# A change to a kernel

A Trainium2 kernel in raw Bass. Each change is traced through the code before it is run; then its result is given, and at the end why.

## The inputs

From the reference program:

~~~python
kernel_name = 'mk_adaln_ffn_d2_seqx_r4_9d24b6'
~~~

The reference program's inputs, by name, type and shape:

~~~text
x: float32 [128, 64, 1024]
itok_B_0_15: int32 [128]
itok_B_6_15: int32 [128]
L0_cond_weights: float32 [16, 64, 64]
L0_ffn_Wq: float32 [64, 1024]
L0_ffn_Wr: float32 [48, 64]
L0_ffn_aux_keys: float32 [256, 64]
L0_ffn_aux_values: float32 [256, 1024]
L0_ffn_Wvd: float32 [64, 1024]
L0_ffn_Wvu: float32 [1024, 64]
L0_ffn_Wu1: float32 [256, 1024]
L0_ffn_bu1: float32 [256]
L0_ffn_Wu2: float32 [1, 256]
L0_ffn_bu2: float32 [1]
L0_ffn_gate_w1: float32 []
L0_ffn_gate_bias: float32 []
L0_ffn_log_rel: float32 [256]
L1_cond_base_weight: float32 [1024, 1024]
L1_cond_base_bias: float32 [1024]
L1_cond_lora_A_w: float32 [32, 16, 1024]
L1_cond_lora_B_w: float32 [32, 1024, 16]
L1_ffn_W_base: float32 [1024, 1024]
L1_ffn_b_base: float32 [1024]
L1_ffn_enc0: float32 [32, 1024]
L1_ffn_enc1: float32 [8, 1024]
L1_ffn_coefs0: float32 [3, 1024, 32]
L1_ffn_coefs1: float32 [3, 1024, 8]
L1_ffn_mask0: bool [3, 1024, 32]
L1_ffn_mask1: bool [3, 1024, 8]
~~~

## The kernel

This version passes the check below. Parts that the changes do not touch are left out, as marked.

~~~python
from contextlib import ExitStack
import numpy as np
import concourse.bass as bass
from concourse import mybir
F32 = mybir.dt.float32
F32R = mybir.dt.float32r
I32 = mybir.dt.int32
U8 = mybir.dt.uint8
ALU = mybir.AluOpType
ACT = mybir.ActivationFunctionType
AX = mybir.AxisListType
P = 128
BATCH, CH, HID = 128, 64, 1024
NT = BATCH * CH // P
KC = HID // P
HALF = HID // 2
NCOND = 16
NLORA, RANK = 32, 16
NUNC = HID // 4
BOT = 64
RDIM = 48
NSLOT = 256
RENC = 40
NEXP = 3
GRP = RANK
NUG, NQG = NUNC // GRP, BOT // GRP
HQW = NUNC + BOT
PAW = HQW + 2 * RANK
LBLK = NLORA * RANK // P
# ... lines 30 to 36 stand in the diff
def product3(pe, out, a_hi, a_lo, b_hi, b_lo, start, stop, skip=False):
    pe.matmul(out, a_hi, b_hi, start=start, stop=False, skip_group_check=skip)
    pe.matmul(out, a_hi, b_lo, start=False, stop=False, skip_group_check=skip)
# ... lines 40 to 44 left out
def known_positive(count):
    return not isinstance(count, int) or count > 0
def build(nc, t):
    with ExitStack() as top:
        def sem(name):
            return top.enter_context(nc.semaphore(name))
        def tile(stack, name, shape, dt=F32, side="left"):
            return stack.enter_context(nc.sbuf_tensor(name, shape, dt, side=side))
        t["w_kinds"] = nc.dram_tensor("w_kinds", (NCOND, CH, 4, CH), F32, kind="Internal").ap()
        t["a_split"] = nc.dram_tensor("a_split", (NLORA, P, 2, KC, RANK), F32, kind="Internal").ap()
# ... lines 55 to 71 stand in the diff
        v = {}
        for name, shape, dt in (
            ("v_x", [P, 2, HID], F32), ("v_hi", [P, 2, HID], F32R), ("v_lo", [P, 2, HID], F32R),
# ... lines 75 to 83 left out
        k_hi, k_lo = setup_block(nc, t, g, v, pair, sem, tile, kstack)
        m_hi = tile(top, "m_hi", [P, KC, HID], F32R, side="right")
        m_lo = tile(top, "m_lo", [P, KC, HID], F32R, side="right")
        fold_block(nc, t, g, v, pair, sem, tile, k_hi, k_lo, m_hi, m_lo)
        kstack.close()
        vstack.close()
        main_block(nc, t, g, pair, sem, tile, m_hi, m_lo)
def var_load(sp, t, g, v, n, slot):
# ... lines 92 to 102 left out
    sp.dma_start(v["v_x"][:, s, :], bass.AP(t["x"].tensor, x_off, [[HID, P], [1, HID]])
                 ).then_inc(v["x_loaded"][s], 16)
    if known_positive(used):
        sp.wait_ge(v["v_mm_done"], used)
    for b in range(2):
        src = bass.AP(t["w_kinds"].tensor, offs[b], [[4 * CH, CH], [CH, 2], [1, CH]])
# ... lines 109 to 120 left out
    pool.tensor_tensor(v["v_lo"][:, s, :], v["v_x"][:, s, :], f(v["v_hi"][:, s, :]),
                       ALU.subtract).then_inc(v["v_lo_ready"], 1)
def var_mm(pe, v, n, slot):
# ... lines 124 to 130 left out
    for h in range(2):
        c = slice(h * HALF, (h + 1) * HALF)
        last = product3(pe, out[:, c], w_hi, w_lo, v["v_hi"][:, s, c], v["v_lo"][:, s, c], True, True)
# ... lines 134 to 136 left out
def var_stats(dve, spacer, g, v, n, slot):
# ... lines 138 to 148 left out
    dve.tensor_copy(g["var"][:, bass.ds(n, 1)], v["v_mv"][:, s, 1:2]).then_inc(v["v_var_ready"], 1)
def setup_block(nc, t, g, v, pair, sem, tile, kstack):
    with ExitStack() as right, ExitStack() as early:
# ... lines 152 to 175 left out
        logrel_lo = tile(early, "logrel_lo", [1, 2 * NSLOT], F32R)
        early.close()
# ... lines 178 to 184 stand in the diff
                 "logrel_split").split()
        s = {n: sem(n) for n in names}
        small = pair[3][:, 0:HALF]
        wa_bank = pair[3][:, HALF:HID]
        kpair = pair[2:4]
        with nc.Block() as block:
            @block.sync
            def _(sp):
                sp.dma_start(w_raw[:], t["cond_w"]).then_inc(s["w_in"], 16)
                sp.dma_start(g["ident"][:], t["ident"]).then_inc(s["w_in"], 16)
                for name in ("cond_ids", "lora_ids"):
                    sp.dma_start(g[name][:], t[name]).then_inc(s["ids_in"], 16)
                sp.dma_start(v["v_x"][:, 0, :], bass.AP(t["x"].tensor, 0, [[HID, P], [1, HID]])
                             ).then_inc(v["x_loaded"][0], 16)
                sp.dma_start(v["v_x"][:, 1, :], bass.AP(t["x"].tensor, P * HID, [[HID, P], [1, HID]])
                             ).then_inc(v["x_loaded"][1], 16)
                sp.wait_ge(s["w_kinds_ready"], 1)
                sp.dma_start(t["w_kinds"].rearrange("n c k d -> c n k d"), f(w_kinds[:])
                             ).then_inc(s["w_stored"], 16)
                sp.wait_ge(s["ids_in"], 32)
                sp.wait_ge(s["w_stored"], 16)
                sp.wait_ge(s["zeroed"], 1)
                for n in range(VAR_A):
# ... lines 208 to 212 left out
                    for b in range(2):
                        off = sp.snap(ids[b] * (CH * 4 * CH))
                        src = bass.AP(t["w_kinds"].tensor, off, [[4 * CH, CH], [CH, 2], [1, CH]])
# ... lines 216 to 301 left out
            def _(pe):
# ... lines 303 to 309 left out
                for c in range(LBLK):
                    pe.wait_ge(s["wvu_split"], 1)
                    pe.wait_ge(s["a_split_ready"], c + 1)
                    for k in range(KC):
                        last = product3(pe, wa_bank[:, c * P:(c + 1) * P],
# ... lines 315 to 321 left out
                for b in range(2):
                    for k in range(KC):
                        last = pe.matmul(small[:, b * BOT:(b + 1) * BOT], av_t[:, k, b * P:(b + 1) * P],
# ... lines 325 to 328 left out
                for h in range(2):
                    for k in range(KC):
                        last = pe.matmul(pair[2][0:RENC, h * HALF:(h + 1) * HALF],
# ... lines 332 to 339 left out
                for k in range(KC):
                    if k >= 2:
                        pe.wait_ge(s["k_sum_ready"], k - 1)
                    for h in range(2):
                        c = slice(h * HALF, (h + 1) * HALF)
                        e = slice(k * P, (k + 1) * P)
                        last = product3(pe, kpair[k % 2][:, c], enc_hi[:, e], enc_lo[:, e],
# ... lines 347 to 350 left out
            def _(dve):
                spacer = g["spacer"][:]
                chain = [0]
                def link(ins):
                    chain[0] += 1
                    ins.then_inc(s["s_chain"], 1)
                    dve.wait_ge(s["s_chain"], chain[0])
                dve.wait_ge(s["w_in"], 32)
                id_b = g["ident"][0:CH, 0:CH].unsqueeze(1).broadcast_to([CH, NCOND, CH])
                dve.tensor_tensor(w_plus[:], w_raw[:], id_b, ALU.add).then_inc(s["w_plus_ready"], 1)
# ... lines 361 to 380 left out
                dve.wait_ge(s["wa_mm_done"], LBLK)
# ... lines 382 to 389 left out
                dve.scalar_tensor_tensor(cs_lo[:], pair[2][0:RENC, :], 0.5, f(cs_hi[:]), ALU.mult,
                                         ALU.subtract).then_inc(s["cs_split"], 1)
# ... lines 392 to 398 left out
def fold_block(nc, t, g, v, pair, sem, tile, k_hi, k_lo, m_hi, m_lo):
    with ExitStack() as st:
        blk_raw = tile(st, "blk_raw", [P, KC, P])
        blk_hi = tile(st, "blk_hi", [P, 2, KC, P], F32R)
        blk_lo = tile(st, "blk_lo", [P, 2, KC, P], F32R)
# ... lines 404 to 426 stand in the diff
                        sp.wait_ge(s["blo_ready"], b if isinstance(b, int) else split)
                    sp.dma_start(blk_raw[:], bass.AP(t["left_blocks"].tensor, off, [[HID, P], [P, KC], [1, P]])
                                 ).then_inc(s["raw_loaded"], 16)
                def var_loads(b):
# ... lines 431 to 441 stand in the diff
                    act.wait_ge(s["raw_loaded"], b * 16 + 16)
                    act.copy(blk_hi[:, i], blk_raw[:]).then_inc(s["bhi_ready"], 1)
                def row_hi(b, q):
                    var_hi(act, v, b * per + (VAR_A + q), q % per)
                def one(b, i, evac, last=False):
                    row_hi(b, 1)
                    row_hi(b, 2)
                    if not last:
                        block_hi(b + 1, 1 - i)
                    row_hi(b, 3)
                    if not last:
                        row_hi(b, 4)
                    act.wait_ge(s["blk_done"], b + 1)
# ... lines 455 to 481 stand in the diff
                    var_lo(pool, v, b * per + (VAR_A + q), q % per)
                def split(b, i):
                    ready = b + 1 if isinstance(b, int) else pool.snap(b + 1)
                    pool.wait_ge(s["bhi_ready"], ready)
                    pool.tensor_tensor(blk_lo[:, i], blk_raw[:], f(blk_hi[:, i]), ALU.subtract
                                       ).then_inc(s["blo_ready"], 1)
                def one(b, i, last=False):
                    row_lo(b, 1)
                    row_lo(b, 2)
                    if not last:
                        split(b + 1, 1 - i)
                    row_lo(b, 3)
                    if not last:
# ... lines 495 to 522 stand in the diff
                    for q in range(per):
                        h, k0 = q // 2, (q % 2) * (KC // 2)
# ... lines 525 to 608 stand in the diff
        for name, shape, dt in (
            ("narrow", [P, 2 + NUG + NQG + 2, 2, KC, GRP], F32R),
            ("xt", [P, 2, HID], F32), ("xt_hi", [P, 2, HID], F32R), ("xt_lo", [P, 2, HID], F32R),
# ... lines 612 to 620 left out
            ("arg", [P, NUNC], F32), ("th", [P, NUNC], F32), ("gelu", [P, NUNC], F32), ("dot", [P, NUNC], F32),
            ("bu1", [P, NUNC], F32), ("wu2", [P, NUNC], F32),
# ... lines 623 to 628 stand in the diff
            return b["out_sb"][:].rearrange("p a (g c) -> p (a g) c", c=KC * GRP)
        def wq_raw(half):
            return b[("probs", "logits")[half]][:].rearrange("p (g c) -> p g c", c=KC * GRP)
        def wu_groups(part):
            return b["narrow"][:, 2:2 + NUG, part].rearrange("p g k r -> p g (k r)")
# ... lines 634 to 636 left out
        col = b["col"]
# ... lines 638 to 643 left out
        out_ps = pair[0]
        pm_ps = pair[1]
        pa_ps = pair[2][:, 0:HALF]
        mix_ps = pair[2][:, HALF:HID]
        score_ps = pair[3][:, 0:HALF]
# ... lines 649 to 656 stand in the diff
                 "ltanh_ready unc_ready clip_ready scaled_ready unorm_ready gtanh_ready gate_ready gated_ready "
                 "qt_ready top8_ready rest_ready penalty_ready logits_ready negmax_ready exp_ready rsum_ready "
                 "scale_ready et_ready uhi_ready u_split ut_ready hm_ready hhi_ready h_ready out_ready").split()
        s = {n: sem("m_" + n) for n in names}
        LPT = 16 * 12
# ... lines 662 to 674 stand in the diff
                    if known_positive(split):
                        sp.wait_ge(s["xlo_ready"], split)
                    sp.dma_start(b["xt"][:, p, :], bass.AP(t["x_t"].tensor, off, [[HID, P], [1, HID]])
                                 ).then_inc(loaded["xt"][p], 16)
                def load_picked(i, p):
                    used = sp.snap(i - 1) if not isinstance(i, int) else i - 1
                    cond = [sp.value_load(g["cond_ids"][:, bass.ds(i * 2 + n, 1)], min_val=0,
                                          max_val=NCOND - 1) for n in range(2)]
                    lora = [sp.value_load(g["lora_ids"][:, bass.ds(i * 2 + n, 1)], min_val=0,
                                          max_val=NLORA - 1) for n in range(2)]
                    w_off = [sp.snap(c * (CH * 4 * CH)) for c in cond]
                    a_off = [sp.snap(c * (P * 2 * KC * RANK)) for c in lora]
                    wa_off = [sp.snap(c * (P * 2 * RANK)) for c in lora]
                    bk_off = [sp.snap(c * (RANK * HID)) for c in lora]
                    if known_positive(used):
                        sp.wait_ge(s["out_done"], used)
                    done = loaded["lora"][p]
                    for n in range(2):
                        rows = slice(n * CH, (n + 1) * CH)
                        sp.dma_start(f(b["bd"][rows, p, :, rows]),
                                     bass.AP(t["w_kinds"].tensor, w_off[n], [[4 * CH, CH], [CH, 4], [1, CH]])
                                     ).then_inc(done, 16)
                        sp.dma_start(f(b["narrow"][:, A_GROUP[p] + n]),
                                     bass.AP(t["a_split"].tensor, a_off[n], [[2 * KC * RANK, P], [1, 2 * KC * RANK]])
                                     ).then_inc(done, 16)
                        sp.dma_start(f(b["wa"][:, p, :, n, :]),
                                     bass.AP(t["wa_split"].tensor, wa_off[n], [[2 * RANK, P], [RANK, 2], [1, RANK]])
                                     ).then_inc(done, 16)
                        bk_h = bass.AP(t["bk_hi"].tensor, bk_off[n], [[HID, RANK], [1, HID]])
                        bk_l = bass.AP(t["bk_lo"].tensor, bk_off[n], [[HID, RANK], [1, HID]])
                        for base, dst, src in ((BOT, "rhs_b", bk_h), (BOT + 2 * RANK, "rhs_b", bk_h),
                                               (0, "rhs_c", bk_l)):
                            r0 = base + n * RANK
                            sp.dma_start(f(b[dst][r0:r0 + RANK, p, :]), src).then_inc(done, 16)
                def store(j, p):
                    off = sp.snap(j * (P * HID)) if not isinstance(j, int) else j * P * HID
                    ready = sp.snap(j + 1) if not isinstance(j, int) else j + 1
# ... lines 712 to 724 stand in the diff
                    i = j * 2 + 2
                    load_x(i + 1, 1)
                    load_picked(i, 0)
# ... lines 728 to 738 left out
                for p in range(2):
                    sp.wait_ge(moved[p], 16 * (NT // 2 + 1))
# ... lines 741 to 750 left out
            def has_old(n):
                return not isinstance(n, int) or n > 0
            def arrived(n, p, each):
# ... lines 754 to 773 stand in the diff
                        act.wait_ge(s["s1b_done"], n)
                        act.copy(b["pm_hi"][:, 0:HALF], pm_ps[:, 0:HALF]).then_inc(s["pm_hi0_ready"], 1)
                        act.copy(b["pm_hi"][:, HALF:], pm_ps[:, HALF:]).then_inc(s["pm_hi1_ready"], 1)
                        act.wait_ge(s["ut_done"], n)
                        act.copy(b["lhs_a"][:], misc_ps[:, 0:P])
                        act.copy(b["lhs_b"][0:BOT, :], misc_ps[0:BOT, 0:P]).then_inc(s["ut_ready"], 1)
                    if has_new(n):
                        act.wait_ge(s["s1a_done"], n + 1)
                        act.copy(b["pa_hi"][:, p, :], pa_ps[:, 0:PAW]).then_inc(s["pa_hi_ready"], 1)
                    if not isinstance(n, int) or n + 1 < NT:
                        split_x(n + 1, 1 - p)
                    if has_old(n):
                        act.wait_ge(s["out_done"], n)
                        act.wait_ge(moved[1 - p], arrived(n - 1, 1 - p, 16))
                        act.copy(b["out_sb"][:, 1 - p, :], out_ps[:]).then_inc(s["out_ready"], 1)
                    if has_new(n):
                        act.wait_ge(s["qt_done"], n + 1)
                        act.copy(b["q_a"][:], misc_ps[:, 0:P])
                        act.copy(b["q_b"][0:BOT, :], misc_ps[0:BOT, 0:P]).then_inc(s["qt_ready"], 1)
# ... lines 793 to 802 left out
                        act.copy(b["e_t"][:].rearrange("p c n -> p (c n)"), misc_ps[:, P:3 * P]
                                 ).then_inc(s["et_ready"], 1)
# ... lines 805 to 810 stand in the diff
                        act.wait_ge(s["unorm_ready"], n + 1)
                        act.activation(c1(GTANH), c1(UNORM), ACT.Tanh, scale=b["gates"][:, 4:5],
                                       bias=b["gates"][:, 5:6]).then_inc(s["gtanh_ready"], 1)
                steps(act, step)
# ... lines 815 to 823 stand in the diff
                    pool.tensor_tensor(b["xt_lo"][:, p, :], b["xt"][:, p, :], f(b["xt_hi"][:, p, :]),
                                       ALU.subtract).then_inc(s["xlo_ready"], 1)
                split_x(0, 0)
                def step(n, p):
                    if not isinstance(n, int) or n + 1 < NT:
                        split_x(n + 1, 1 - p)
# ... lines 830 to 836 stand in the diff
                        last = product3(pe, out_ps[:, c], g["wvu_hi"][:, k, :], g["wvu_lo"][:, k, :],
                                        m_hi[:, k, c], m_lo[:, k, c], k == 0, k == KC - 1)
                last.then_inc(s["v_mm_ready"], 1)
# ... lines 840 to 847 stand in the diff
                        pe.wait_ge(s["xlo_ready"], n + 1)
                        pe.wait_ge(loaded["lora"][p], arrived(n, p, LPT))
                        if known_positive(n):
                            pe.wait_ge(s["pa_lo_ready"], n)
                    for k in range(KC):
                        if has_new(n):
# ... lines 854 to 856 left out
                            n_h, n_l = (b["narrow"][:, g0:g0 + 2 + NUG + NQG, part, k, :] for part in range(2))
                            last = product3(pe, pa_ps[:, 0:PAW], x_h, x_l, n_h, n_l, k == 0, k == KC - 1)
# ... lines 859 to 864 stand in the diff
                            for c in range(2):
                                last = pe.matmul(misc_ps[:, 3 * P:3 * P + BOT], b["e_t"][:, c, :], g["vd"][:, c, :],
                                                 start=(c == 0), stop=(c == 1))
                            last.then_inc(s["u_done"], 1)
                        if k == 4:
                            pe.wait_ge(s["u_split"], n)
                            pe.transpose(misc_ps[:, 0:P], f(b["u_sb"][:]), g["ident"][:]).then_inc(s["ut_done"], 1)
# ... lines 872 to 880 left out
                    if has_old(n):
                        pe.wait_ge(s["pm_lo1_ready"], n)
                        w_h, w_l = b["bd"][:, o, 2, :], b["bd"][:, o, 3, :]
                        cs = [slice(0, HALF), slice(HALF, HID)]
                        for lhs, rhs, start in ((w_h, "pm_hi", True), (w_h, "pm_lo", False), (w_l, "pm_hi", False)):
# ... lines 886 to 892 stand in the diff
                            for c in cs:
                                last = pe.matmul(out_ps[:, c], lhs, rhs[:, c], start=False, stop=end)
                        last.then_inc(s["out_done"], 1)
                    if has_new(n):
# ... lines 897 to 899 left out
                        product3(pe, mix_ps[:, 0:HQW], b["bd"][:, p, 0, :], b["bd"][:, p, 1, :],
                                 b["pa_hi"][:, p, HQ[p]], b["pa_lo"][:, p, HQ[p]],
# ... lines 902 to 907 stand in the diff
                            first, end = k == 0, k == KC - 1
                            for lhs, m, a, z in ((x_h, m_hi, first, False), (x_h, m_lo, False, False),
                                                 (x_l, m_hi, False, end)):
                                for h in range(2):
                                    c = slice(h * HALF, (h + 1) * HALF)
                                    last = pe.matmul(pm_ps[:, c], lhs, m[:, k, c], start=a, stop=z)
                            if end:
                                last.then_inc(s["s1b_done"], 1)
# ... lines 916 to 928 left out
                            if k == 6:
                                pe.wait_ge(s["exp_ready"], n + 1)
                                for c in range(2):
                                    last = pe.transpose(misc_ps[:, (c + 1) * P:(c + 2) * P],
                                                        b["probs"][:, c * P:(c + 1) * P], g["ident"][:])
                                last.then_inc(s["et_done"], 1)
                steps(pe, step)
            @block.vector
            def _(dve):
                spacer = g["spacer"][:]
                chain = [0]
                def link(ins):
                    chain[0] += 1
# ... lines 942 to 956 stand in the diff
                last.then_inc(s["wq_split"], 1)
                dve.wait_ge(s["gate_in"], 16)
                dve.tensor_scalar(b["gates"][:, 3:6], b["gates"][:, 0:3], 0.5, None, ALU.mult
                                  ).then_inc(s["gates_ready"], 1)
                dve.wait_ge(s["va_ready"], 1)
                for p in range(2):
# ... lines 963 to 968 stand in the diff
                        dve.wait_ge(s["pm_hi0_ready"], n)
                        dve.tensor_tensor(b["pm_lo"][:, 0:HALF], pm_ps[:, 0:HALF], f(b["pm_hi"][:, 0:HALF]),
                                          ALU.subtract).then_inc(s["pm_lo0_ready"], 1)
# ... lines 972 to 977 left out
                        dve.scalar_tensor_tensor(b["u_sb"][:, BOT:], u_ps, c1(SCALE), f(b["u_sb"][:, 0:BOT]),
                                                 ALU.mult, ALU.subtract).then_inc(s["u_split"], 1)
                        dve.wait_ge(s["pm_hi1_ready"], n)
                        dve.tensor_tensor(b["pm_lo"][:, HALF:], pm_ps[:, HALF:], f(b["pm_hi"][:, HALF:]),
                                          ALU.subtract).then_inc(s["pm_lo1_ready"], 1)
# ... lines 983 to 986 left out
                        dve.tensor_copy(b["lhs_c"][0:2 * RANK, :], b["hm"][:]).then_inc(s["hhi_ready"], 1)
                        dve.tensor_copy(b["lhs_b"][BOT:BOT + 2 * RANK, :], b["hm"][:])
                        dve.wait_ge(s["hhi_ready"], n)
                        dve.tensor_tensor(b["lhs_b"][BOT + 2 * RANK:, :], b["hm"][:], f(b["lhs_c"][0:2 * RANK, :]),
                                          ALU.subtract).then_inc(s["h_ready"], 1)
                    if has_new(n):
                        dve.wait_ge(s["pa_hi_ready"], n + 1)
                        dve.tensor_tensor(b["pa_lo"][:, p, :], pa_ps[:, 0:PAW], f(b["pa_hi"][:, p, :]),
                                          ALU.subtract).then_inc(s["pa_lo_ready"], 1)
                        q_ps = mix_ps[:, NUNC:NUNC + BOT]
                        dve.wait_ge(s["mixq_done"], n + 1)
                        dve.tensor_copy(b["query"][:, 0:BOT], q_ps).then_inc(s["q_hi_ready"], 1)
# ... lines 999 to 1058 left out
def kernel(**inputs):
# ... lines 1060 to 1068 left out
    lora_b = a["L1_cond_lora_B_w"]
# ... lines 1070 to 1073 left out
    rows = np.broadcast_to
    wvu = chunks(a["L0_ffn_Wvu"])
    data = {
# ... lines 1077 to 1091 left out
        "masks": np.ascontiguousarray(expert(masks)).view(np.int32),
        "enc": np.concatenate([a["L1_ffn_enc0"], a["L1_ffn_enc1"]], axis=0),
# ... lines 1094 to 1101 stand in the diff
        "wq_t": groups(a["L0_ffn_Wq"]),
        "bu1": rows(a["L0_ffn_bu1"].reshape(1, NUNC), (P, NUNC)),
        "wu2": rows(a["L0_ffn_Wu2"].reshape(1, NUNC), (P, NUNC)),
# ... lines 1105 to 1109 left out
    for name, value in data.items():
        value = np.ascontiguousarray(value)
        arrays["in_" + name] = value
        aps[name] = nc.dram_tensor("in_" + name, value.shape, mybir.dt.from_np(value.dtype),
                                   kind="ExternalInput").ap()
# ... lines 1115 to 1118 left out
~~~

## The check

Each version is built for the chip and then run in the instruction-level simulator with its race detector on. The run must end, and the outputs must be finite and agree with the reference within bounds. A version can fail by a data race, a semaphore race, a deadlock, NaN or inf, wrong values, a read of memory that it has not written, or a refusal by the build. The simulator fills memory that was never written with NaN and refuses most reads of bytes that still belong to an earlier tile.

## Change 1, to the kernel above

~~~diff
--- before.py
+++ after.py
@@ -30,7 +30,7 @@
 LPB = NLORA // LBLK
 NEG = -1.0e30
 REPLACED = -3.0e38
-VAR_A, VAR_M, VAR_B = 16, 32, 16
+VAR_A = 16
 TANH_C = 0.7978845608028654
 def f(ap):
     return ap.bitcast(F32)
@@ -55,17 +55,16 @@
         t["wa_split"] = nc.dram_tensor("wa_split", (NLORA, P, 2, RANK), F32, kind="Internal").ap()
         t["bk_hi"] = nc.dram_tensor("bk_hi", (NLORA * RANK, HID), F32, kind="Internal").ap()
         t["bk_lo"] = nc.dram_tensor("bk_lo", (NLORA * RANK, HID), F32, kind="Internal").ap()
-        t["const_split"] = nc.dram_tensor("const_split", (2, HID), F32, kind="Internal").ap()
         pair = [top.enter_context(nc.psum_tensor(f"pair{n}", [P, HID], F32)) for n in range(4)]
         g = {}
         for name, shape, dt in (
-            ("ident", [P, P], F32), ("lora_mask", [2 * RANK, P], F32),
+            ("ident", [P, P], F32), ("ident_r", [P, P], F32R), ("lora_mask", [2 * RANK, P], F32),
             ("ones", [P, P], F32), ("spacer", [1, 1], F32),
             ("cond_ids", [1, BATCH], I32), ("lora_ids", [1, BATCH], I32),
             ("vd", [P, 2, BOT], F32),
             ("wvu_hi", [P, KC, P], F32R), ("wvu_lo", [P, KC, P], F32R),
             ("router_a", [P, 2 * NSLOT], F32R), ("router_b", [P, 2 * NSLOT], F32R),
-            ("var", [P, NT], F32), ("norm_var", [P, NT], F32),
+            ("var", [P, NT], F32), ("norm_var", [P, NT], F32), ("const_part", [P, HID], F32),
         ):
             g[name] = tile(top, name, shape, dt)
         vstack = top.enter_context(ExitStack())
@@ -178,7 +177,7 @@
         k_hi = tile(kstack, "k_hi", [P, KC, HID], F32R)
         k_lo = tile(kstack, "k_lo", [P, KC, HID], F32R)
         names = ("ids_in w_in enc_in coefs_in av_in a_in wvu_in keys_in logrel_in fourier_in wbase_in "
-                 "w_stored a_stored wa_stored logrel_placed s_chain p_chain c_chain zeroed w_plus_ready w_hi_ready w_kinds_ready "
+                 "w_stored a_stored wa_stored logrel_placed s_chain zeroed w_plus_ready w_hi_ready w_kinds_ready "
                  "enc_hi_ready enc_split wvu_hi_ready wvu_split wsum_ready a_hi_ready a_split_ready "
                  "wa_mm_done wa_split_ready vd_mm_done vd_ready wtw_mm_done wtw_ready g_mm_done "
                  "router_ready cs_mm_done cs_hi_ready cs_split k_mm_done k_sum_ready k_hi_ready "
@@ -404,23 +403,18 @@
         bk_hi = tile(st, "bk_hi_sb", [P, HID], F32R)
         bk_lo = tile(st, "bk_lo_sb", [P, HID], F32R)
         bb = tile(st, "bb", [P, KC])
-        b_base = tile(st, "b_base", [1, HID])
-        u = {n: tile(st, "lv_" + n, [P, NT]) for n in ("u", "d", "m", "ln", "num", "log")}
-        col = tile(st, "col", [P, 4])
-        part = v["v_x"]
-        const_hi, const_lo = v["v_hi"], v["v_lo"]
         names = ("raw_loaded bhi_ready blo_ready blk_done evac_hi_ready banks_free bk_stored bias_in "
-                 "f_chain lnu_ready lsum_in mean_done part_ready const_mm_done const_hi_ready "
-                 "const_ready const_stored diag_chain").split()
+                 "part_cleared c_chain").split()
         s = {n: sem(n) for n in names}
         zpair = pair[2:4]
-        NM = KC
-        per = VAR_M // NM
+        NB = LBLK + KC
+        per = (NT - VAR_A) // NB
         with nc.Block() as block:
             @block.sync
             def _(sp):
                 sp.dma_start(bb[:], t["cond_bias"]).then_inc(s["bias_in"], 16)
-                sp.dma_start(b_base[:], t["b_base"]).then_inc(s["bias_in"], 16)
+                sp.wait_ge(s["part_cleared"], 1)
+                sp.dma_start(g["const_part"][0:1, :], t["b_base"]).then_inc(s["bias_in"], 16)
                 def load_block(b):
                     off = b * (P * HID) if isinstance(b, int) else sp.snap(b * (P * HID))
                     if known_positive(b):
@@ -431,11 +425,11 @@
                     for q in range(per):
                         var_load(sp, t, g, v, b * per + (VAR_A + q), q)
                 load_block(0)
-                with sp.Fori(0, NM + LBLK - 1) as b:
+                with sp.Fori(0, NB - 1) as b:
                     split = sp.snap(b + 1)
                     load_block(b + 1)
                     var_loads(b)
-                var_loads(NM + LBLK - 1)
+                var_loads(NB - 1)
             @block.scalar
             def _(act):
                 def block_hi(b, i):
@@ -455,27 +449,31 @@
                     evac(zpair[i])
                 def evac_m(b):
                     def go(z):
-                        act.copy(m_hi[:, bass.ds(b, 1), :].rearrange("p a n -> p (a n)"), z[:]
+                        act.copy(m_hi[:, bass.ds(b - LBLK, 1), :].rearrange("p a n -> p (a n)"), z[:]
                                  ).then_inc(s["evac_hi_ready"], 1)
                     return go
                 def evac_bk(b):
                     def go(z):
-                        if b > NM:
-                            act.wait_ge(s["bk_stored"], (b - NM) * 32)
+                        if b:
+                            act.wait_ge(s["bk_stored"], b * 32)
                         act.copy(bk_hi[:], z[:]).then_inc(s["evac_hi_ready"], 1)
                     return go
+                def store(b):
+                    act.wait_ge(s["banks_free"], b + 3)
+                    for part, src in (("bk_hi", bk_hi), ("bk_lo", bk_lo)):
+                        act.dma_start(t[part][b * P:(b + 1) * P, :], f(src[:])).then_inc(s["bk_stored"], 16)
                 block_hi(0, 0)
                 row_hi(0, 0)
-                with act.Fori(0, NM // 2) as j:
-                    b = j * 2
+                for b in range(LBLK):
+                    one(b, b % 2, evac_bk(b))
+                    store(b)
+                with act.Fori(0, KC // 2 - 1) as j:
+                    b = j * 2 + LBLK
                     one(b, 0, evac_m(b))
                     one(b + 1, 1, evac_m(b + 1))
-                for b in range(NM, NM + LBLK):
-                    one(b, b % 2, evac_bk(b), b == NM + LBLK - 1)
-                act.wait_ge(s["f_chain"], 1)
-                act.activation(u["ln"][:], u["u"][:], ACT.Ln).then_inc(s["lnu_ready"], 1)
-                act.wait_ge(s["const_mm_done"], 1)
-                act.wait_ge(s["bias_in"], 32)
+                one(NB - 2, 0, evac_m(NB - 2))
+                one(NB - 1, 1, evac_m(NB - 1), last=True)
+                act.wait_ge(s["bk_stored"], 32 * LBLK)
             @block.gpsimd
             def _(pool):
                 def row_lo(b, q):
@@ -495,28 +493,15 @@
                         row_lo(b, 4)
                 split(0, 0)
                 row_lo(0, 0)
-                with pool.Fori(0, NM // 2) as j:
+                with pool.Fori(0, NB // 2 - 1) as j:
                     b = j * 2
                     one(b, 0)
                     one(b + 1, 1)
-                def store(b):
-                    rows = (b - NM) * (P * HID)
-                    pool.wait_ge(s["banks_free"], b + 3)
-                    pool.dma_start(bass.AP(t["bk_hi"].tensor, rows, [[HID, P], [1, HID]]), f(bk_hi[:])
-                                   ).then_inc(s["bk_stored"], 16)
-                    pool.dma_start(bass.AP(t["bk_lo"].tensor, rows, [[HID, P], [1, HID]]), f(bk_lo[:])
-                                   ).then_inc(s["bk_stored"], 16)
-                for b in range(NM, NM + LBLK):
-                    one(b, b % 2, b == NM + LBLK - 1)
-                    store(b)
-                pool.wait_ge(s["bk_stored"], 32 * LBLK)
-                pool.wait_ge(s["const_ready"], 1)
-                pool.dma_start(t["const_split"][0:1, :], f(const_hi[0:1, 0, :])).then_inc(s["const_stored"], 16)
-                pool.dma_start(t["const_split"][1:2, :], f(const_lo[0:1, 0, :])).then_inc(s["const_stored"], 16)
-                pool.wait_ge(s["const_stored"], 32)
+                one(NB - 2, 0)
+                one(NB - 1, 1, last=True)
             @block.tensor
             def _(pe):
-                def one(b, i):
+                def one(b, i, identity=False):
                     pe.wait_ge(s["blo_ready"], b + 1)
                     pe.wait_ge(s["banks_free"], b + 1)
                     z = zpair[i]
@@ -525,84 +510,53 @@
                         c = slice(h * HALF, (h + 1) * HALF)
                         for k in range(k0, k0 + KC // 2):
                             last = product3(pe, z[:, c], blk_hi[:, i, k, :], blk_lo[:, i, k, :],
-                                            k_hi[:, k, c], k_lo[:, k, c], k == 0, k == KC - 1)
+                                            k_hi[:, k, c], k_lo[:, k, c], k == 0,
+                                            k == KC - 1 and not identity, skip=identity)
                         if q == per - 1:
+                            if identity:
+                                d = z[:, bass.ds((b - LBLK) * P, P)]
+                                last = pe.matmul(d, g["ident_r"][:], g["ident_r"][:], start=False, stop=True,
+                                                 skip_group_check=True)
                             last.then_inc(s["blk_done"], 1)
                         var_mm(pe, v, b * per + (VAR_A + q), q)
-                with pe.Fori(0, NM // 2) as j:
+                with pe.Fori(0, LBLK // 2) as j:
                     b = j * 2
                     one(b, 0)
                     one(b + 1, 1)
-                with pe.Fori(0, LBLK // 2) as j:
-                    b = j * 2 + NM
-                    one(b, 0)
-                    one(b + 1, 1)
-                pe.wait_ge(s["lsum_in"], 1)
-                pe.matmul(pair[0][:, 0:1], g["ones"][:], col[:, 0:1], start=True, stop=True
-                          ).then_inc(s["mean_done"], 1)
-                pe.wait_ge(s["part_ready"], 1)
-                for h in range(2):
-                    c = slice(h * HALF, (h + 1) * HALF)
-                    last = pe.matmul(pair[1][0:1, c], g["ones"][:, 0:1], part[:, 0, c], start=True, stop=True)
-                last.then_inc(s["const_mm_done"], 1)
+                with pe.Fori(0, KC // 2) as j:
+                    b = j * 2 + LBLK
+                    one(b, 0, identity=True)
+                    one(b + 1, 1, identity=True)
             @block.vector
             def _(dve):
                 spacer = g["spacer"][:]
-                chain = [0]
-                def link(ins):
-                    chain[0] += 1
-                    ins.then_inc(s["f_chain"], 1)
-                    dve.wait_ge(s["f_chain"], chain[0])
-                def one(b, i, lo_dst, guard=None):
+                def one(b, i, lo, hi, beside=None):
                     for q in range(per):
                         var_stats(dve, spacer, g, v, b * per + (VAR_A + q), q)
+                        if beside is not None:
+                            beside(b, q)
                     dve.wait_ge(s["evac_hi_ready"], b + 1)
-                    src, hi = lo_dst
-                    dve.tensor_tensor(src, zpair[i][:], f(hi), ALU.subtract).then_inc(s["banks_free"], 1)
-                def m_dst(b):
-                    a = m_lo[:, bass.ds(b, 1), :].rearrange("p a n -> p (a n)")
-                    h = m_hi[:, bass.ds(b, 1), :].rearrange("p a n -> p (a n)")
-                    return a, h
-                dve.memset(col[:], 0.0).then_inc(s["banks_free"], 2)
-                with dve.Fori(0, NM // 2) as j:
-                    b = j * 2
-                    one(b, 0, m_dst(b))
-                    one(b + 1, 1, m_dst(b + 1))
-                with dve.Fori(0, LBLK // 2) as j:
-                    b = j * 2 + NM
-                    one(b, 0, (bk_lo[:], bk_hi[:]))
-                    one(b + 1, 1, (bk_lo[:], bk_hi[:]))
-                var = g["var"][:]
-                dve.wait_ge(v["v_var_ready"], NT)
-                link(dve.tensor_scalar(u["u"][:], var, 1.0, None, ALU.add))
-                link(dve.tensor_scalar(u["d"][:], u["u"][:], -1.0, None, ALU.add))
-                link(dve.tensor_scalar(u["m"][:], u["d"][:], 0.0, None, ALU.is_equal))
-                link(dve.tensor_tensor(u["d"][:], u["d"][:], u["m"][:], ALU.add))
-                link(dve.reciprocal(u["d"][:], u["d"][:]))
-                dve.wait_ge(s["lnu_ready"], 1)
-                link(dve.tensor_tensor(u["num"][:], u["ln"][:], u["m"][:], ALU.add))
-                link(dve.tensor_tensor(u["num"][:], u["num"][:], u["d"][:], ALU.mult))
-                link(dve.tensor_tensor(u["log"][:], u["num"][:], var, ALU.mult))
-                dve.tensor_reduce(col[:, 0:1], u["log"][:], AX.X, ALU.add).then_inc(s["lsum_in"], 1)
-                dve.wait_ge(s["bias_in"], 32)
-                for k in range(KC):
-                    for kk, src in ((0, k_hi), (1, k_lo)):
-                        if k == 0 and kk == 0:
-                            link(dve.tensor_scalar(part[:, 0, :], f(src[:, k, :]), bb[:, k:k + 1], None, ALU.mult))
-                        else:
-                            link(dve.scalar_tensor_tensor(part[:, 0, :], f(src[:, k, :]), bb[:, k:k + 1],
-                                                          part[:, 0, :], ALU.mult, ALU.add))
-                dve.tensor_tensor(part[0:1, 0, :], part[0:1, 0, :], b_base[:], ALU.add
-                                  ).then_inc(s["part_ready"], 1)
-                dve.wait_ge(s["mean_done"], 1)
-                link(dve.tensor_scalar(col[:, 1:2], pair[0][:, 0:1], 1.0 / (NT * P), 1e-6, ALU.mult, ALU.add))
-                link(dve.reciprocal(col[:, 2:3], col[:, 1:2]))
-                link(dve.tensor_scalar(u["num"][:], u["log"][:], col[:, 2:3], 0.5, ALU.mult, ALU.mult))
-                link(dve.tensor_scalar(g["norm_var"][:], u["num"][:], 1.25, None, ALU.add))
-                dve.wait_ge(s["const_mm_done"], 1)
-                link(dve.tensor_copy(const_hi[0:1, 0, :], pair[1][0:1, :]))
-                dve.tensor_tensor(const_lo[0:1, 0, :], pair[1][0:1, :], f(const_hi[0:1, 0, :]), ALU.subtract
-                                  ).then_inc(s["const_ready"], 1)
+                    dve.tensor_tensor(lo, zpair[i][:], f(hi), ALU.subtract).then_inc(s["banks_free"], 1)
+                def const_step(b, q):
+                    n = b * per + q
+                    k, src = n // 2, (k_hi, k_lo)[n % 2]
+                    if n:
+                        dve.wait_ge(s["c_chain"], n)
+                    else:
+                        dve.wait_ge(s["bias_in"], 32)
+                    dve.scalar_tensor_tensor(part[:], f(src[:, k, :]), bb[:, k:k + 1], part[:], ALU.mult,
+                                             ALU.add).then_inc(s["c_chain"], 1)
+                def m_rows(b):
+                    return [m[:, bass.ds(b - LBLK, 1), :].rearrange("p a n -> p (a n)") for m in (m_lo, m_hi)]
+                part = g["const_part"]
+                dve.memset(part[:], 0.0).then_inc(s["part_cleared"], 1)
+                dve.tensor_copy(g["ident_r"][:], g["ident"][:]).then_inc(s["banks_free"], 2)
+                for b in range(LBLK):
+                    one(b, b % 2, bk_lo[:], bk_hi[:], const_step)
+                with dve.Fori(0, KC // 2) as j:
+                    b = j * 2 + LBLK
+                    one(b, 0, *m_rows(b))
+                    one(b + 1, 1, *m_rows(b + 1))
 def main_block(nc, t, g, pair, sem, tile, m_hi, m_lo):
     with ExitStack() as st:
         b = {}
@@ -623,6 +577,8 @@
             ("rest", [P, NSLOT], F32), ("penalty", [P, NSLOT], F32), ("logits", [P, NSLOT], F32),
             ("probs", [P, NSLOT], F32),
             ("top8", [P, 8], F32), ("col", [P, 16], F32), ("gates", [P, 8], F32),
+            ("mean", [P, 4], F32), ("lv_u", [P, NT], F32), ("lv_d", [P, NT], F32), ("lv_is1", [P, NT], F32),
+            ("lv_ln", [P, NT], F32), ("lv_num", [P, NT], F32), ("lv_log", [P, NT], F32),
         ):
             b[name] = tile(st, "t_" + name, shape, dt)
         def wu_raw():
@@ -649,8 +605,9 @@
         misc_ps = pair[3][:, HALF:HID]
         loaded = {n: [sem(f"{n}_loaded{p}") for p in range(2)] for n in ("xt", "lora")}
         moved = [sem(f"out_slot_moved{p}") for p in range(2)]
-        names = ("wq_in row_in gate_in const_in wu_hi_ready wu_split wq_hi_ready wq_split cleared "
-                 "diag_ready v_mm_ready va_ready vb_ready gates_ready m_chain "
+        names = ("wq_in row_in gate_in const_cleared const_done const_hi_ready const_placed lvu_ready ln_ready lsum1_ready "
+                 "mean_done norm_ready wu_hi_ready wu_split wq_hi_ready wq_split cleared "
+                 "v_mm_ready va_ready vb_ready gates_ready m_chain "
                  "xhi_ready xlo_ready s1a_done s1b_done mixq_done qt_done score_done et_done u_done ut_done "
                  "h_done out_done pa_hi_ready pa_lo_ready pm_hi0_ready pm_hi1_ready pm_lo0_ready pm_lo1_ready "
                  "q_hi_ready q_split z_ready z2_ready arg_ready tanh_ready gelu_ready lsum_ready "
@@ -662,13 +619,12 @@
         with nc.Block() as block:
             @block.sync
             def _(sp):
+                sp.dma_start(b["xt"][:, 0, :], bass.AP(t["x_t"].tensor, 0, [[HID, P], [1, HID]])
+                             ).then_inc(loaded["xt"][0], 16)
                 for p in range(2):
                     sp.dma_start(b["out_sb"][:, p, :], t["wu1_t"][:, p, :]).then_inc(moved[p], 16)
                 sp.dma_start(b["probs"][:], t["wq_t"][:, 0:NSLOT]).then_inc(s["wq_in"], 16)
                 sp.dma_start(b["logits"][:], t["wq_t"][:, NSLOT:]).then_inc(s["wq_in"], 16)
-                sp.dma_start(b["bu1"][:], t["bu1"]).then_inc(s["row_in"], 16)
-                sp.dma_start(b["wu2"][:], t["wu2"]).then_inc(s["row_in"], 16)
-                sp.dma_start(b["gates"][:, 0:3], t["gate_params"]).then_inc(s["gate_in"], 16)
                 def load_x(i, p):
                     off = sp.snap(i * (P * HID)) if not isinstance(i, int) else i * P * HID
                     split = sp.snap(i - 1) if not isinstance(i, int) else i - 1
@@ -712,13 +668,12 @@
                     sp.wait_ge(s["out_ready"], ready)
                     sp.dma_start(bass.AP(t["out"].tensor, off, [[HID, P], [1, HID]]), b["out_sb"][:, p, :]
                                  ).then_inc(moved[p], 16)
-                load_x(0, 0)
-                for p in range(2):
-                    sp.dma_start(f(b["rhs_c"][2 * RANK:2 * RANK + 2, p, :]), t["const_split"]
-                                 ).then_inc(s["const_in"], 16)
                 sp.wait_ge(s["cleared"], 1)
+                load_picked(0, 0)
                 load_x(1, 1)
-                load_picked(0, 0)
+                sp.dma_start(b["bu1"][:], t["bu1"]).then_inc(s["row_in"], 16)
+                sp.dma_start(b["wu2"][:], t["wu2"]).then_inc(s["row_in"], 16)
+                sp.dma_start(b["gates"][:, 0:3], t["gate_params"]).then_inc(s["gate_in"], 16)
                 load_x(2, 0)
                 load_picked(1, 1)
                 with sp.Fori(0, NT // 2 - 2) as j:
@@ -754,20 +709,28 @@
                 return (n - p) * (each // 2) + each
             @block.scalar
             def _(act):
+                def split_x(i, p):
+                    act.wait_ge(loaded["xt"][p], arrived(i, p, 16))
+                    if known_positive(i - 1):
+                        act.wait_ge(s["s1b_done"], i - 1)
+                    act.copy(b["xt_hi"][:, p, :], b["xt"][:, p, :]).then_inc(s["xhi_ready"], 1)
+                split_x(0, 0)
                 for p in range(2):
                     act.wait_ge(moved[p], 16)
                 act.copy(wu_groups(0), wu_raw()).then_inc(s["wu_hi_ready"], 1)
                 act.wait_ge(s["wq_in"], 32)
                 act.copy(wq_groups(0, 0), wq_raw(0))
                 act.copy(wq_groups(1, 0), wq_raw(1)).then_inc(s["wq_hi_ready"], 1)
-                def split_x(i, p):
-                    act.wait_ge(loaded["xt"][p], arrived(i, p, 16))
-                    if known_positive(i - 1):
-                        act.wait_ge(s["s1b_done"], i - 1)
-                    act.copy(b["xt_hi"][:, p, :], b["xt"][:, p, :]).then_inc(s["xhi_ready"], 1)
-                split_x(0, 0)
                 act.wait_ge(s["v_mm_ready"], 1)
                 act.copy(b["rhs_a"][:], out_ps[:]).then_inc(s["va_ready"], 1)
+                act.wait_ge(s["const_done"], 1)
+                act.wait_ge(s["const_cleared"], 1)
+                for row in (2 * RANK, BOT):
+                    for p in range(2):
+                        last = act.copy(b["rhs_c"][row:row + 1, p, :], pm_ps[row:row + 1, :])
+                last.then_inc(s["const_hi_ready"], 1)
+                act.wait_ge(s["lvu_ready"], 1)
+                act.activation(b["lv_ln"][:], b["lv_u"][:], ACT.Ln).then_inc(s["ln_ready"], 1)
                 act.wait_ge(s["gates_ready"], 1)
                 def step(n, p):
                     if has_old(n):
@@ -805,6 +768,8 @@
                         act.wait_ge(s["lsum_ready"], n + 1)
                         act.activation(c1(LTANH), c1(LSUM), ACT.Tanh, scale=0.25, bias=b["gates"][:, 3:4]
                                        ).then_inc(s["ltanh_ready"], 1)
+                        if not has_old(n):
+                            act.wait_ge(s["norm_ready"], 1)
                         act.wait_ge(s["ltanh_ready"], n + 1)
                         act.activation(c1(UNC), c1(LTANH), ACT.Identity, scale=1.25,
                                        bias=g["norm_var"][:, bass.ds(n, 1)]).then_inc(s["unc_ready"], 1)
@@ -815,9 +780,6 @@
             @block.gpsimd
             def _(pool):
                 pool.memset(f(b["bd"][:]), 0.0).then_inc(s["cleared"], 1)
-                pool.wait_ge(s["wu_hi_ready"], 1)
-                pool.tensor_tensor(wu_groups(1), wu_raw(), f(wu_groups(0)), ALU.subtract
-                                   ).then_inc(s["wu_split"], 1)
                 def split_x(i, p):
                     ready = i + 1 if isinstance(i, int) else pool.snap(i + 1)
                     pool.wait_ge(s["xhi_ready"], ready)
@@ -830,7 +792,10 @@
                 steps(pool, step)
             @block.tensor
             def _(pe):
-                pe.wait_ge(s["diag_ready"], 1)
+                for h in range(2):
+                    c = slice(h * HALF, (h + 1) * HALF)
+                    last = pe.matmul(pm_ps[:, c], g["ones"][:], g["const_part"][:, c], start=True, stop=True)
+                last.then_inc(s["const_done"], 1)
                 for h in range(2):
                     c = slice(h * HALF, (h + 1) * HALF)
                     for k in range(KC):
@@ -840,8 +805,6 @@
                 pe.wait_ge(s["wu_split"], 1)
                 pe.wait_ge(s["wq_split"], 1)
                 pe.wait_ge(s["cleared"], 1)
-                pe.wait_ge(s["const_in"], 32)
-                pe.wait_ge(s["vb_ready"], 1)
                 def step(n, p):
                     o = 1 - p
                     if has_new(n):
@@ -859,6 +822,11 @@
                             if k == KC - 1:
                                 last.then_inc(s["s1a_done"], 1)
                         if not has_old(n):
+                            if k == KC // 2:
+                                pe.wait_ge(s["vb_ready"], 1)
+                                pe.wait_ge(s["lsum1_ready"], 1)
+                                pe.matmul(out_ps[:, 0:1], g["ones"][:], b["mean"][:, 0:1], start=True, stop=True
+                                          ).then_inc(s["mean_done"], 1)
                             continue
                         if k == 0:
                             pe.wait_ge(s["et_ready"], n)
@@ -886,7 +854,7 @@
                             for c in cs:
                                 pe.matmul(out_ps[:, c], lhs, b[rhs][:, c], start=start, stop=False)
                         pe.wait_ge(s["h_ready"], n)
-                        nc_rows = 2 * RANK + 2
+                        nc_rows = BOT + 1
                         for lhs, rhs, end in ((b["lhs_a"][:], b["rhs_a"][:], False),
                                               (b["lhs_b"][:], b["rhs_b"][:, o, :], False),
                                               (b["lhs_c"][0:nc_rows, :], b["rhs_c"][0:nc_rows, o, :], True)):
@@ -902,6 +870,8 @@
                                  True, True).then_inc(s["mixq_done"], 1)
                         if known_positive(n):
                             pe.wait_ge(s["pm_lo1_ready"], n)
+                        if not has_old(n):
+                            pe.wait_ge(s["const_placed"], 1)
                         for k in range(KC):
                             x_h = b["xt_hi"][:, p, k * P:(k + 1) * P]
                             x_l = b["xt_lo"][:, p, k * P:(k + 1) * P]
@@ -942,15 +912,11 @@
                     ins.then_inc(s["m_chain"], 1)
                     dve.wait_ge(s["m_chain"], chain[0])
                 dve.memset(f(b["q_b"][BOT:P, :]), 1.0)
-                dve.memset(f(b["lhs_c"][2 * RANK:BOT, :]), 1.0)
-                for k in range(KC):
-                    d = slice(k * P, (k + 1) * P)
-                    tmp = b["rest"][:, 0:P] if k % 2 == 0 else b["rest"][:, P:2 * P]
-                    link(dve.tensor_tensor(tmp, f(m_hi[:, k, d]), f(m_lo[:, k, d]), ALU.add))
-                    link(dve.tensor_tensor(tmp, tmp, g["ident"][:], ALU.add))
-                    link(dve.tensor_copy(m_hi[:, k, d], tmp))
-                    link(dve.tensor_tensor(m_lo[:, k, d], tmp, f(m_hi[:, k, d]), ALU.subtract))
-                dve.memset(b["top8"][:], 0.0).then_inc(s["diag_ready"], 1)
+                dve.memset(f(b["lhs_c"][:]), 1.0)
+                dve.memset(f(b["rhs_c"][2 * RANK:BOT, :, :]), 0.0).then_inc(s["const_cleared"], 1)
+                dve.wait_ge(s["wu_hi_ready"], 1)
+                dve.tensor_tensor(wu_groups(1), wu_raw(), f(wu_groups(0)), ALU.subtract
+                                  ).then_inc(s["wu_split"], 1)
                 dve.wait_ge(s["wq_hi_ready"], 1)
                 for half in range(2):
                     last = dve.tensor_tensor(wq_groups(half, 1), wq_raw(half), f(wq_groups(half, 0)), ALU.subtract)
@@ -963,6 +929,29 @@
                     last = dve.tensor_tensor(b["rhs_b"][0:BOT, p, :], out_ps[0:BOT, :],
                                              f(b["rhs_a"][0:BOT, :]), ALU.subtract)
                 last.then_inc(s["vb_ready"], 1)
+                var = g["var"][:]
+                dve.tensor_scalar(b["lv_u"][:], var, 1.0, None, ALU.add).then_inc(s["lvu_ready"], 1)
+                dve.wait_ge(s["lvu_ready"], 1)
+                link(dve.tensor_scalar(b["lv_d"][:], b["lv_u"][:], -1.0, None, ALU.add))
+                link(dve.tensor_scalar(b["lv_is1"][:], b["lv_d"][:], 0.0, None, ALU.is_equal))
+                link(dve.tensor_tensor(b["lv_d"][:], b["lv_d"][:], b["lv_is1"][:], ALU.add))
+                link(dve.reciprocal(b["lv_d"][:], b["lv_d"][:]))
+                dve.wait_ge(s["ln_ready"], 1)
+                link(dve.tensor_tensor(b["lv_num"][:], b["lv_ln"][:], b["lv_is1"][:], ALU.add))
+                link(dve.tensor_tensor(b["lv_num"][:], b["lv_num"][:], b["lv_d"][:], ALU.mult))
+                link(dve.tensor_tensor(b["lv_log"][:], b["lv_num"][:], var, ALU.mult))
+                dve.tensor_reduce(b["mean"][:, 0:1], b["lv_log"][:], AX.X, ALU.add).then_inc(s["lsum1_ready"], 1)
+                dve.wait_ge(s["const_hi_ready"], 1)
+                for p in range(2):
+                    last = dve.tensor_tensor(b["rhs_c"][BOT:BOT + 1, p, :], pm_ps[BOT:BOT + 1, :],
+                                             f(b["rhs_c"][BOT:BOT + 1, p, :]), ALU.subtract)
+                last.then_inc(s["const_placed"], 1)
+                dve.wait_ge(s["mean_done"], 1)
+                link(dve.tensor_scalar(b["mean"][:, 1:2], out_ps[:, 0:1], 1.0 / (NT * P), 1e-6, ALU.mult, ALU.add))
+                link(dve.reciprocal(b["mean"][:, 2:3], b["mean"][:, 1:2]))
+                link(dve.tensor_scalar(b["lv_num"][:], b["lv_log"][:], b["mean"][:, 2:3], 0.5, ALU.mult, ALU.mult))
+                dve.tensor_scalar(g["norm_var"][:], b["lv_num"][:], 1.25, None, ALU.add
+                                  ).then_inc(s["norm_ready"], 1)
                 dve.wait_ge(s["row_in"], 32)
                 def step(n, p):
                     if has_old(n):
@@ -1094,8 +1083,8 @@
         "fourier": fourier_matrix(HID).reshape(KC, P, HID),
         "w_base_t": a["L1_ffn_W_base"].T.reshape(KC, P, HID),
         "left_blocks": np.concatenate([
-            a["L1_cond_base_weight"].reshape(KC, P, KC, P).transpose(2, 1, 0, 3),
-            lora_b.reshape(LBLK, LPB, KC, P, RANK).transpose(0, 3, 2, 1, 4).reshape(LBLK, P, KC, P)]),
+            lora_b.reshape(LBLK, LPB, KC, P, RANK).transpose(0, 3, 2, 1, 4).reshape(LBLK, P, KC, P),
+            a["L1_cond_base_weight"].reshape(KC, P, KC, P).transpose(2, 1, 0, 3)]),
         "cond_bias": a["L1_cond_base_bias"].reshape(KC, P).T,
         "b_base": a["L1_ffn_b_base"].reshape(1, HID),
         "wu1_t": groups(a["L0_ffn_Wu1"]).reshape(P, 2, HID),
~~~

### Trace

1. The diff, in order.
- Constants: VAR_M and VAR_B go.
- DRAM and `g`: `const_split` goes. `ident_r` (512 B) and `const_part` (4096 B) join `g`.
- Setup names: `p_chain` and `c_chain` go.
- Fold: `b_base`, the `u` tiles and `col` go. `part_cleared` and a new `c_chain` come. NB = LBLK + KC.
- Fold sync: `b_base` goes into `const_part[0:1]`.
- Fold scalar: LoRA blocks first, and the bk stores move here from gpsimd.
- Fold PE: the identity is added in PSUM.
- Fold vector: `const_step` runs beside the stats, and the log-variance work leaves.
- Main: new `mean` and `lv_*` tiles, new semaphores, loads reordered, `wu_split` on vector, constant rows 32 and 64 of `rhs_c`, mean matmul in step 0.
- Host: `left_blocks` is reordered.

2. Counts. LBLK = 32*16/128 = 4, KC = 8, NB = 12, NT = 64, so per = 48//12 = 4. Rows run from 16 to 11*4+16+3 = 63. Sync loads block 0, then blocks 1..11 in 11 trips. Scalar does 0..3 unrolled, 4..9 in three trips, then 10 and 11. Gpsimd does 0..9 in five trips, then 10 and 11. PE does 2*2 + 4*2 = 12; vector does 4 + 8 = 12. Slots stay b % 2 since LBLK is even. The host puts four LoRA blocks first, then eight base blocks, matching `b - LBLK`.

3. Can the bk stores on scalar overwrite or deadlock? `store(b)` waits for `banks_free` b+3: 2 from the `ident_r` copy plus one per evacuated block, so for b = 0 it is met once `bk_lo` of block 0 is written. Vector needs rows 4b..4b+3 and `evac_hi_ready` b+1, all supplied by scalar before the store. No cycle. At b = 1, `evac_bk` waits for `bk_stored` 32, both DMAs of block 0, before writing `bk_hi`; vector's `bk_lo` write waits for `evac_hi_ready`, issued after that. The pair in flight is waited only at its full 32, and the final wait is 128 = 32*4. The Trainium skill's DMA page warns about two transfers sharing a semaphore; only the total of both is used here. Closed by `act.wait_ge(s["bk_stored"], b * 32)`.

4. Does `const_part` have ordered writers? Memset increments `part_cleared`; sync waits, then loads row 0. `const_step` n = 0 waits for `bias_in` 32, which covers `bb` too and follows the memset. For b = 0..3 and q = 0..3, n = 0..15, so k = 0..7 with `k_hi` and `k_lo` each once. Each n > 0 waits `c_chain` n, so the in-place sum is never read stale. `c_chain` in the fold does not clash, as the setup name was deleted. Uses of `p_chain` in left-out lines cannot be seen.

5. The identity in PSUM. For b = 4, `d = z[:, bass.ds((b - LBLK) * P, P)]` is columns 0..127; for b = 7, 384..511; for b = 8, 512..639; for b = 11, 896..1023. None crosses the 512-column bank edge. It is issued at q == 3, after both halves' products, with start=False. By the Trainium skill's PSUM page it adds where the bit is set, and each half's k == 0 matmul set the bits of that column range. `ident_r.T @ ident_r` is the identity, and block kb needs it at columns kb*128, the same `d` as the removed diagonal loop. `blk_done` is now attached to this last matmul. Half the bank pair never gets stop=True; all these matmuls carry the skip flag, and `last_mm` has no effect on data. `ident_r` is written before `banks_free` first reaches 2, and PE waits on that.

6. `m_hi` and `m_lo` are then split from z including the 1.0, so the main loop for the diagonal is no longer needed. Removing `diag_ready` leaves the v matmuls relying on the fold block's end.

7. Constant rows. PE computes ones.T @ `const_part` into `pm_ps`, giving the full column sum on all 128 partitions. Scalar waits `const_done` and `const_cleared`, then copies rows 32 and 64. Vector clears rows 32..63 first, waits `const_hi_ready`, then turns row 64 into the remainder. Rows 33..63 are zero, and `lhs_c` is 1.0 in rows 32..64, so K = 65 adds hi + lo exactly once. `load_picked` writes only rows 0..31 of `rhs_c`. Start partitions 32 and 64 are quadrant starts. The row count of `rhs_c` and `lhs_c` stands in left-out lines; the old memset bounded by BOT rather than by the end of `lhs_c` hints at more than 64 rows but does not prove it.

8. Who next writes `pm_ps`? Step 0's s1b matmuls, after `pe.wait_ge(s["const_placed"], 1)`. Vector's reads are over by then, and scalar's precede `const_hi_ready`. For the constant rows, scalar and vector never read `pm_ps` together: vector waits for scalar's last copy. While scalar reads `pm_ps`, PE writes other pairs and vector reads `out_ps`, so no bank is shared.

9. Mean matmul at k == 4 of step 0: it writes `out_ps[:, 0:1]` after `vb_ready`, which follows `va_ready`, so both readers of v are done. `lsum1_ready` covers `mean[:, 0:1]`. The open accumulation is in `pa_ps`, another bank. The next `out_ps` write is in step 1 behind `pm_lo1_ready`, which vector raises after its linked reads of the mean.

10. Startup deadlock check. Sync: xt0, raw loads, `cleared`, picked 0, x1, bu1, wu2, gates, then x2 waiting `xlo_ready` 1. Scalar: x split, wu, wq, v copy, const copy, `lvu_ready`, Ln, `gates_ready`. Vector: memsets, `wu_split`, wq split, gates, vb, `lv_u`, `ln_ready`, `lsum1_ready`, `const_hi_ready`, `const_placed`, then `mean_done`. PE: const, v, `wu_split`, `wq_split`, `cleared`, step 0. At k = 4 it needs vector up to `lsum1_ready`, which needs only scalar's Ln; scalar needs only PE's finished prologue. After that vector's `mean_done` is met. Every wait points back to something already issuable. Picked 0 gives 2*6 = 12 DMAs, 192, as LPT expects.

11. Log-variance chain: each dependent vector instruction is separated by `link` or `lvu_ready`; Ln reads `lv_u` after its increment. The result increments `norm_ready`, which scalar waits for at n = 0 before using `norm_var`. `top8` loses its memset, which carried `diag_ready`; `top8_ready` suggests a maximum writes it before use, though the lines are left out. `wu_split` on vector reads SBUF after `wu_hi_ready`, and PE waits for it before `out_sb` is reused.

12. Space. Fold: k and m 131072, v 24576, g about 20500, fold tiles 28704, in all about 204900 B plus small unseen v tiles, below about 208 KiB and lower than before there. Main gains 1552 B beyond `g`. Setup gains 4608 B; its tiles are left out, so no total can be formed.

13. Weighing. No fault is met on the printed lines. The riskiest new access is the reuse of `pm_ps` for the constant rows before step 0's s1b, closed by `const_placed`; next is the unstopped PSUM group with the identity, closed by the bits set at k == 0. Residual doubt lies in the unseen `rhs_c` height, the setup space and the simulator's view of the group. The forecast is a pass.

Verdict before the run: it passes the check (chance of passing: 80 in 100).

### Result

The version passed the check.

## Why change 1 passed

A near version failed with a data race:

~~~text
RaceCondition: Serialization hazard (Pool instruction with Q7 core 2 writing SBUF partitions 32-47 then Pool instruction with Q7 core 0 writing SBUF partitions 32-47): the earlier instruction is Pool instruction #108 and engine Pool is only synchronized with Pool instructions through #107 when the current instruction issues; two Q7 cores both reading, or both writing, the same 16 SBUF partitions at the same time can corrupt data and hang the Pool engine (seen on trn2 hardware). Make the Pool engine wait for the earlier instruction's completion before it issues the current one.
Earlier instruction:
I-3574 :  PL Memset out=[dt.float32@t_bd_set:[[1024, 128], [1, 1024]]] mode=Const constant=0 
[cut]
~~~

From that version to this one:

~~~diff
--- before.py
+++ after.py
@@ -606,5 +606,5 @@
         loaded = {n: [sem(f"{n}_loaded{p}") for p in range(2)] for n in ("xt", "lora")}
         moved = [sem(f"out_slot_moved{p}") for p in range(2)]
-        names = ("wq_in row_in gate_in const_done const_hi_ready const_placed lvu_ready ln_ready lsum1_ready "
+        names = ("wq_in row_in gate_in const_cleared const_done const_hi_ready const_placed lvu_ready ln_ready lsum1_ready "
                  "mean_done norm_ready wu_hi_ready wu_split wq_hi_ready wq_split cleared "
                  "v_mm_ready va_ready vb_ready gates_ready m_chain "
@@ -725,5 +725,5 @@
                 act.copy(b["rhs_a"][:], out_ps[:]).then_inc(s["va_ready"], 1)
                 act.wait_ge(s["const_done"], 1)
-                act.wait_ge(s["cleared"], 1)
+                act.wait_ge(s["const_cleared"], 1)
                 for row in (2 * RANK, BOT):
                     for p in range(2):
@@ -780,6 +780,5 @@
             @block.gpsimd
             def _(pool):
-                pool.memset(f(b["bd"][:]), 0.0)
-                pool.memset(f(b["rhs_c"][2 * RANK:BOT, :, :]), 0.0).then_inc(s["cleared"], 1)
+                pool.memset(f(b["bd"][:]), 0.0).then_inc(s["cleared"], 1)
                 def split_x(i, p):
                     ready = i + 1 if isinstance(i, int) else pool.snap(i + 1)
@@ -915,4 +914,5 @@
                 dve.memset(f(b["q_b"][BOT:P, :]), 1.0)
                 dve.memset(f(b["lhs_c"][:]), 1.0)
+                dve.memset(f(b["rhs_c"][2 * RANK:BOT, :, :]), 0.0).then_inc(s["const_cleared"], 1)
                 dve.wait_ge(s["wu_hi_ready"], 1)
                 dve.tensor_tensor(wu_groups(1), wu_raw(), f(wu_groups(0)), ALU.subtract
~~~

The easiest place to break was the zeroing of rows 32 to 63 of `rhs_c` at the start of the main block. The near version did it on Pool, right after `pool.memset(f(b["bd"][:]), 0.0)`, with no wait between.

The rule comes from the message: two Q7 cores must not both write, or both read, the same 16 SBUF partitions at once. Cores are counted from the operand's start partition. The `bd` memset starts at 0, so core 2 writes partitions 32-47. The `rhs_c` memset starts at 32, so core 0 writes 32-47. The message names this pair of cores and prints the `bd` memset as the earlier instruction. The later one is cut and is likely the `rhs_c` memset. The Trainium skill's GPSIMD Engine Reference agrees that consecutive Pool instructions are no barrier between the cores.

Here `dve.memset(f(b["rhs_c"][2 * RANK:BOT, :, :]), 0.0).then_inc(s["const_cleared"], 1)` does the zeroing on the vector engine. Pool's next compute is the `xt_lo` split over `xt`, `xt_hi` and `xt_lo`, which start at partition 0, so each core keeps its own partitions. Scalar's `act.wait_ge(s["const_cleared"], 1)` orders the zeros before row 32 is overwritten, and `cleared` still guards `bd` for the loads.

On a chip. No chip run of this version is shown, and a pass in the simulator leaves that open.

The trace in hindsight. The forecast was right. Step 7 came nearest: it follows the vector clearing and `const_cleared`. No step looks at Pool's neighbouring instructions or the Q7 core map, so the risk shown by the near version was never tested.

Step 10 is false twice. It says vector up to `lsum1_ready` "needs only scalar's Ln"; vector also waits for `wu_hi_ready`, `wq_hi_ready`, `gate_in` and `va_ready`. It says "scalar needs only PE's finished prologue"; before Ln, scalar also waits for loads, `const_cleared` and `lvu_ready`. These waits still form no cycle.

The pass settles for the simulator the doubts of steps 7, 12 and 13: the height of `rhs_c`, the setup space and the unstopped group. Step 11's writer of `top8` was guessed from a semaphore name.

To carry over. When a change adds or moves a Pool compute instruction, compare its start partition with its Pool neighbours' and count the Q7 cores from each start; where two cores meet on the same 16 partitions, look for a completion wait between them.
